# A change to a kernel

A Trainium2 kernel in raw Bass. Each change is traced through the code before it is run; then its result is given, and at the end why.

## The inputs

From the reference program:

~~~python
kernel_name = 'mk_vit_tower_cls_d1_tok_img1024_r4_9cdd1b'
~~~

The reference program's inputs, by name, type and shape:

~~~text
x: float32 [64, 3, 96, 96]
cls_tok: float32 [1, 1, 256]
L0_tok_pixel_masks: float32 [4, 1, 168, 168]
L0_tok_conv_w: float32 [256, 3, 14, 14]
L0_tok_class_emb: float32 [256]
L0_tok_la_ln_q_g: float32 [256]
L0_tok_la_ln_q_b: float32 [256]
L0_tok_la_wq: float32 [256, 256]
L0_tok_la_ln_kv_g: float32 [256]
L0_tok_la_ln_kv_b: float32 [256]
L0_tok_la_wkv: float32 [256, 512]
L0_tok_la_proj_w: float32 [256, 256]
L0_tok_la_proj_b: float32 [256]
L0_tok_ga_ln_q_g: float32 [256]
L0_tok_ga_ln_q_b: float32 [256]
L0_tok_ga_wq: float32 [256, 256]
L0_tok_ga_ln_kv_g: float32 [256]
L0_tok_ga_ln_kv_b: float32 [256]
L0_tok_ga_wkv: float32 [256, 512]
L0_tok_ga_proj_w: float32 [256, 256]
L0_tok_ga_proj_b: float32 [256]
L0_tok_mod_w: float32 [256, 256]
L0_tok_mod_b: float32 [256]
L0_attn_Wq: float32 [256, 128]
L0_attn_Wk: float32 [256, 32]
L0_attn_Wv: float32 [256, 64]
L0_attn_Wp: float32 [256, 256]
L0_attn_bp: float32 [256]
L0_ffn_gate_w: float32 [256, 8]
L0_ffn_gate_up_w: float32 [8, 256, 1024]
L0_ffn_down_w: float32 [8, 512, 256]
~~~

## The kernel

This version passes the check below. Parts that the changes do not touch are left out, as marked.

~~~python
from contextlib import ExitStack
import numpy as np
import concourse.bass as bass
import concourse.mybir as mybir
from concourse.alu_op_type import AluOpType as ALU
F32 = mybir.dt.float32
F32R = mybir.dt.float32r
ACT = mybir.ActivationFunctionType
AX = mybir.AxisListType
P = 128
B = 64
PATCH, GRID = 14, 6
KC = 3 * PATCH * PATCH
KCH = [(k * P, min(P, KC - k * P)) for k in range(-(-KC // P))]
C = 256
CC = C // P
NW = 9
TILES = 2 * NW
GT = 3
GROUPS = TILES // GT
HL, DL = 8, 32
T = 6
# ... lines 23 to 25 left out
E, F = 8, 512
FQ = F // P
RT = 3
ROWS = RT * P
EPS = 1e-5
HI, LO = 0, 1
PRODUCTS = [(HI, HI), (HI, LO), (LO, HI)]
COL_TILES = (2, 0, 1)
OUT_BANKS = ((2, 4), (0, 7), (1, 2))
FIRST = B - 2
NCOL = 3 * P - FIRST
SOFT = 11
VSTEPS = 5
# ... lines 39 to 41 left out
TOKENS = [(1, 2), (3, 4), (0, 5)]
BLOCKS = [(0, 3), (3, 5), (5, 6)]
PAIR_AT = [0]
for _i0, _i1 in BLOCKS:
    PAIR_AT.append(PAIR_AT[-1] + (_i1 - _i0) * _i1)
PAIRS = PAIR_AT[-1]
# ... lines 48 to 54 stand in the diff
        out[name] = (at, width)
        at += width
    return out, at
TOK_W, TOK_N = columns([
    ("wkv", CC * 2 * C), ("wq", CC * C), ("kv_g", CC), ("kv_b", CC), ("q_g", CC), ("q_b", CC),
    ("gq_g", CC), ("gq_b", CC), ("gkv_g", CC), ("gkv_b", CC), ("proj", CC * C), ("gwq", CC * C),
    ("gwkT", CC * C), ("gwv", CC * C), ("gproj", CC * C), ("mod", CC * C)])
TOK_FIRST = TOK_W["proj"][0]
ATT_W, ATT_N = columns([("qkv", CC * (QW + KW + VW)), ("wp", CC * C), ("gate", CC * E)])
CON_W, CON_N = columns([("ident", P), ("alibi", PAIRS * HS), ("headmask", CC * HL), ("expand", C),
                        ("earlier", E * E), ("later", E * E)])
BIAS_W, BIAS_N = columns([("proj_b", C), ("mod_b", C), ("bp", C)])
# ... lines 67 to 73 stand in the diff
KV_BANKS = 4
RED_BANK = (2, 0)
QUERY_BANK = (3, 0)
LOT_BANK = (2, 4)
LO_BANK = (3, 5)
ROW_BANK = (6, 7, 5)
# ... lines 80 to 93 stand in the diff
SPLIT_N = max(2 * 2 * len(KCH) * GT * P + 2 * len(KCH) * C + 2 * 2 * CC * GT * P + 2 * CC * 2 * C,
              FQ * 2 * FFN_A + 2 * 2 * FQ * FFN_B + 2 * 2 * FQ * ROWS + 2 * CC * ROWS)
def tower_kernel(nc, xa, xb, conv_w, tok_w, att_w, consts, biases, rows, ffn_w, out):
    ctx = ExitStack()
    with ctx:
# ... lines 99 to 134 left out
        loT = sb("loT", [P, 2, CC, P])
# ... lines 136 to 138 left out
        clsT = sb("clsT", [P, CC])
# ... lines 140 to 144 left out
        gsc = sb("gsc", [P, 4, HL])
        gexr = sb("gexr", [P, 2, HL])
        gm = sb("gm", [P, HL])
        gsub = sb("gsub", [P, 4, HL])
        gexp = sb("gexp", [P, 4, HL])
        gsum = sb("gsum", [P, HL])
        grec = sb("grec", [P, HL])
# ... lines 152 to 178 left out
        gsplit = sb("gsplit", [P, 2, CC, E], F32R)
# ... lines 180 to 185 left out
        aws, bws, hids, ms = carve(split[:, :], (FQ, 2, FFN_A), (2, 2, FQ * FFN_B), (2, 2 * FQ, ROWS), (2, CC, ROWS))
        (hT,) = carve(tok[:, 0:CC * 3 * C], (T, CC, 2, B))
# ... lines 188 to 190 left out
        inn, acc, midn, ctxT = carve(pe_rows[:, :, :, :].rearrange("p w n c -> p (w n c)"),
# ... lines 192 to 197 left out
        bank = [ctx.enter_context(nc.psum_tensor(f"bank{i}", [P, 512], F32)) for i in range(8)]
# ... lines 199 to 208 left out
        wqkv, wp, gate = w_att("qkv"), w_att("wp"), w_att("gate")
# ... lines 210 to 216 left out
        filled = [sem(f"filled{i}") for i in range(8)]
        drained = [sem(f"drained{i}") for i in range(8)]
# ... lines 219 to 222 left out
        gate_hi, gate_split, m_hi = sem("gate_hi"), sem("gate_split"), sem("m_hi")
        a_hi, a_split, b_hi, b_split = sem("a_hi"), sem("a_split"), sem("b_hi"), sem("b_split")
        hid_hi, hid_split, hid_zero = sem("hid_hi"), sem("hid_split"), sem("hid_zero")
# ... lines 226 to 237 left out
        vprod_step = sem("vprod_step")
        pool_values, dve_values = sem("pool_values"), sem("dve_values")
# ... lines 240 to 243 left out
        gexp_done, gstep = sem("gexp_done"), sem("gstep")
# ... lines 245 to 249 left out
        att_step, aexp_done = [sem(f"att_step{k}") for k in range(3)], [sem(f"aexp_done{k}") for k in range(3)]
# ... lines 251 to 254 left out
        def wait_free(eng, b, name):
            n = FILLS[b].index(name)
            if n:
                eng.wait_ge(drained[b], n)
        def wait_full(eng, b, name):
            eng.wait_ge(filled[b], FILLS[b].index(name) + 1)
        def wait_copied(eng, b, name):
            eng.wait_ge(drained[b], FILLS[b].index(name) + 1)
# ... lines 263 to 274 left out
        def spread(ap, axis, n):
            ap = ap.unsqueeze(axis)
            shape = list(ap.shape)
            shape[axis] = n
            return ap.broadcast_to(shape)
# ... lines 280 to 293 left out
        def token_values(eng, i, j0=0, j1=None):
            j1 = i + 1 if j1 is None else j1
            (k, i0, i1), = [(k, *ends) for k, ends in enumerate(BLOCKS) if ends[0] <= i < ends[1]]
            x = PAIR_AT[k] + (i - i0) * i1
            return eng.tensor_tensor(pv[:, pv_at[i] + j0:pv_at[i] + j1, :].rearrange("p j (h e) -> p j h e", e=DV),
                                     v6[:, j0:j1, :, :].rearrange("p j a (g e) -> p j (a g) e", e=DV),
                                     spread(p6[:, x + j0:x + j1, :], 3, DV), ALU.mult)
# ... lines 301 to 342 left out
        def _(pe):
            def conv(i):
# ... lines 345 to 394 left out
            def two_chunk(b, name, lhs, rhs):
# ... lines 396 to 398 left out
                mm.then_inc(filled[b], 1)
# ... lines 400 to 405 left out
            def keys_values(i):
# ... lines 407 to 410 left out
                wait_free(pe, b, f"kv{i}")
# ... lines 412 to 416 left out
                mm.then_inc(filled[b], 1)
            def class_column():
                wait_normed(pe, "class")
                wait_free(pe, 1, "clsT")
                for c in range(CC):
                    mm = pe.transpose(bank[1][:, 2 * c:2 * c + 2], crow[0:2, c * P:(c + 1) * P], ident[0:2, 0:2])
                mm.then_inc(filled[1], 1)
            def class_query():
                pe.wait_ge(cls_step, 1)
                wait_free(pe, 1, "gq")
                for m in range(CC):
                    for c in range(CC):
                        mm = pe.matmul(bank[1][:, m:m + 1], gwq[:, c, m * P:(m + 1) * P], clsT[:, c:c + 1],
                                       start=(c == 0), stop=(c == CC - 1))
                mm.then_inc(filled[1], 1)
            def class_keys():
                pe.wait_ge(cls_step, 2)
                wait_free(pe, 1, "u")
                for m in range(CC):
                    for c in range(CC):
                        mm = pe.matmul(bank[1][:, m * HL:(m + 1) * HL], gwkT[:, c, m * P:(m + 1) * P], gqblk[:, c, :],
# ... lines 438 to 444 stand in the diff
            def class_values_mean():
                wait_free(pe, 7, "gwv_mean")
                pe.wait_ge(tok_rest_in, 16)
                for m in range(CC):
                    for c in range(CC):
# ... lines 450 to 454 left out
                mm.then_inc(filled[7], 1)
            def first_aggregate():
                pe.wait_ge(vsum_step, 2)
                for c in range(CC):
                    turn(c, "agg0", [vprod[:, 0, c * P:(c + 1) * P]])
# ... lines 460 to 468 stand in the diff
                            mm.then_inc(filled[c], 1)
            def local_begin(wt):
                pe.wait_ge(redb_done, wt + 1)
                if wt == 0:
                    wait_copied(pe, 3, "turn5")
                else:
                    wait_copied(pe, 5, f"kv{TILES - 1}")
# ... lines 476 to 482 left out
            def local_columns(wt):
                pe.wait_ge(lo_copied, wt + 1)
                turn(LOT_BANK[wt], f"loT{wt}", [lor[:, wt, c * P:(c + 1) * P] for c in range(CC)])
            def patch_begin(wt):
                wait_free(pe, ROW_BANK[wt], f"wp{wt}")
                pe.wait_ge(bias_in, 64)
                pe.matmul(bank[ROW_BANK[wt]][:, 0:C], ident, brow("mod_b"), start=True, stop=False)
            def patch_rows(wt):
                wait_copied(pe, LOT_BANK[wt], f"loT{wt}")
                for c in range(CC):
                    mm = pe.matmul(bank[ROW_BANK[wt]][:, 0:C], loT[:, wt, c, :], mod[:, c, :], start=False, stop=(c == CC - 1))
                mm.then_inc(h_full, 1)
            def global_scores(wt):
                wait_copied(pe, LOT_BANK[wt], f"loT{wt}")
                if wt == 0:
                    wait_copied(pe, 1, "u_mean")
# ... lines 499 to 501 left out
                if wt == 1:
                    mm.then_inc(filled[3], 1)
            def global_values():
                wait_free(pe, 4, "gv")
                wait_copied(pe, 7, "gwv_mean")
# ... lines 507 to 509 left out
                mm.then_inc(filled[4], 1)
# ... lines 511 to 528 left out
            def out_begin(j):
                wait_normed(pe, f"in{j}")
                pe.wait_ge(residual_done, j + 1)
                pe.matmul(bank[ROW_BANK[j]][:, 0:C], ident, acc[:, j, :], start=True, stop=False)
# ... lines 533 to 575 left out
            def qkv(name, part=None):
                b, tokens = QKV[name]
                wait_free(pe, b, name)
                w = QW + KW + VW
                for n, t in enumerate(tokens):
                    if part in (None, n):
                        for c in range(CC):
                            mm = pe.matmul(bank[b][:, n * w:(n + 1) * w], hT[:, t, c, :, :].rearrange("p s b -> p (s b)"),
                                           wqkv[:, c, :], start=(c == 0), stop=(c == CC - 1))
                if part in (None, len(tokens) - 1):
                    mm.then_inc(filled[b], 1)
            def tile_qkv(j, name, part=None):
                wait_copied(pe, 2, f"in{j}")
                qkv(name, part)
            def turn_context(k, b):
                i0, i1 = BLOCKS[k]
                wait_free(pe, b, f"ctx{k}")
                for n, t in enumerate([t for t in CTX_ORDER if i0 <= t < i1]):
                    for j in range(t + 1):
                        mm = pe.matmul(bank[b][:, n * P:(n + 1) * P], pv[:, pv_at[t] + j, :], ident, start=(j == 0), stop=(j == t))
                mm.then_inc(filled[b], 1)
            def out_proj(j, copied):
                b = ROW_BANK[j]
                for cb, name in copied:
                    wait_copied(pe, cb, name)
                n = CTX_ORDER.index(TOKENS[j][0])
                for half in range(2):
                    mm = pe.matmul(bank[b][:, 0:C], ctxT[:, half, n:n + 2, :].rearrange("p t b -> p (t b)"), wp[:, half, :],
                                   start=False, stop=(half == 1))
                mm.then_inc(filled[b], 1)
            def turn_mid(j, b):
                wait_normed(pe, f"mid{j}")
                turn(b, f"mid{j}", [midn[:, j, c * P:(c + 1) * P] for c in range(CC)])
            def router(j, b):
                wait_copied(pe, b, f"mid{j}")
                n = COL_TILES.index(j)
                for c in range(CC):
                    for m, (px, pw) in enumerate(PRODUCTS):
                        mm = pe.matmul(bank[2][:, j * E:(j + 1) * E], ms[:, px, c, n * P:(n + 1) * P], gsplit[:, pw, c, :],
                                       start=(c == 0 and m == 0), stop=(c == CC - 1 and m == 2))
                return mm
# ... lines 617 to 625 stand in the diff
            patch_begin(0)
            patch_rows(0)
# ... lines 628 to 646 stand in the diff
            turn_in(2)
            tile_qkv(1, "qkv1", 1)
# ... lines 649 to 675 stand in the diff
                    pe.wait_ge(silu_done, n - 1)
                    pe.wait_ge(hid_done, n - 1)
                for half, b, ready in ((0, q % 2, gate_ready), (1, 5 + q % 2, up_ready)):
                    for c in range(CC):
                        for m, (pw, px) in enumerate(PRODUCTS):
                            a = (half * CC + c) * P
                            mm = pe.matmul(bank[b][:, 0:NCOL], aws[:, q, pw, a:a + P], ms[:, px, c, FIRST:ROWS],
                                           start=(c == 0 and m == 0), stop=(c == CC - 1 and m == 2))
                    mm.then_inc(ready, 1)
            def down(s, e):
                pe.wait_ge(b_split, FQ * (e + 1))
                for i, (j, b) in enumerate(OUT_BANKS):
                    pe.wait_ge(acc_done, RT * e + i + 1)
                    a = COL_TILES.index(j) * P
                    for q in range(FQ):
                        if i == 0:
                            pe.wait_ge(hid_split, FQ * e + q + 1)
                        for m, (px, pw) in enumerate(PRODUCTS):
                            mm = pe.matmul(bank[b][:, 0:C], hids[:, px, s * FQ + q, a:a + P],
# ... lines 695 to 706 left out
            for b in (0, 1, 5, 6):
                pe.wait_ge(drained[b], len(FILLS[b]))
            pe.wait_ge(hid_zero, 1)
            gate_up(0, 0)
            gate_up(1, 1)
            for _, b in OUT_BANKS:
                pe.wait_ge(drained[b], len(FILLS[b]))
# ... lines 714 to 717 left out
        def _(act):
# ... lines 719 to 743 left out
            def weights_scaled():
                wait_full(act, 6, "bv")
                for c in range(CC):
                    cols = slice(2 * c * C, 2 * (c + 1) * C)
                    ins = act.activation(w_tok("wkv")[:, cols], w_tok("wkv")[:, cols], ACT.Identity,
                                         scale=w_tok("kv_g")[:, c:c + 1])
# ... lines 750 to 783 left out
            def normalise(dst, src, name):
                act.wait_ge(nmr_done, SHIFTED.index(name) + 1)
                k = LNS.index(name)
                return act.activation(dst, src, ACT.Identity, scale=rstd[:, k, 0:1], bias=nmr[:, k:k + 1])
# ... lines 788 to 791 left out
            def residual_copy(j):
                b = ROW_BANK[j]
                wait_full(act, b, f"wp{j}")
                wait_normed(act, f"mid{j}")
                act.copy(acc[:, j, :], bank[b][:, 0:C]).then_inc(drained[b], 1)
# ... lines 797 to 808 left out
            def copy_pair(b, name, dst):
                wait_full(act, b, name)
                act.copy(dst[:, :, :].rearrange("p c n -> p (c n)"), bank[b][:, 0:2 * P]).then_inc(drained[b], 1)
            def window_exp(wt):
                act.wait_ge(soft_step, SOFT * wt + 8)
                act.activation(pr[:, wt, :, :], scs[:, wt, :, :], ACT.Exp, scale=C ** -0.5).then_inc(exp_done, 1)
# ... lines 815 to 863 left out
            wait_full(act, CONV_BANK[TILES - 1], f"conv{TILES - 1}")
            weights_hi(0, 0, 16)
            act.wait_ge(att_in, 16)
            act.copy(hT[:, 0, :, :, :].rearrange("p c s b -> p c (s b)"), spread(tokT[:, :], 2, P)).then_inc(tok_cols, 1)
            keys_values_copy(5)
            def hT_copy(j):
# ... lines 870 to 874 left out
                ins.then_inc(drained[2], 1)
            def qkv_copy(name):
                b, tokens = QKV[name]
                ts = slice(tokens[0], tokens[-1] + 1)
                wait_full(act, b, name)
                w = QW + KW + VW
                got = bank[b][:, 0:len(tokens) * w].rearrange("p (t n) -> p t n", n=w)
                act.copy(q6[0:B, ts, :], got[0:B, :, 0:QW // 2])
                act.copy(q6[B:P, ts, :], got[B:P, :, QW // 2:QW])
                act.copy(k6[:, ts, :, :], spread(got[:, :, QW:QW + KW], 2, 2))
                act.copy(v6[:, ts, :, :], spread(got[:, :, QW + KW:w], 2, 2)).then_inc(drained[b], 1)
            def attention_exp(k):
                act.wait_ge(att_step[k], 4)
                pairs = slice(PAIR_AT[k], PAIR_AT[k + 1])
                act.activation(p6[:, pairs, :], s6c[:, pairs, :], ACT.Exp).then_inc(aexp_done[k], 1)
            def context_copy(k, b):
                i0, i1 = BLOCKS[k]
                slots = [n for n, t in enumerate(CTX_ORDER) if i0 <= t < i1]
                wait_full(act, b, f"ctx{k}")
                act.copy(ctxT[:, :, slots[0]:slots[-1] + 1, :].rearrange("p s t b -> p t s b"),
                         bank[b][:, 0:len(slots) * P].rearrange("p (t s b) -> p t s b", s=2, b=B)).then_inc(drained[b], 1)
            def experts_input_hi(j, b):
                n = COL_TILES.index(j)
                wait_full(act, b, f"mid{j}")
# ... lines 899 to 947 stand in the diff
                n = FQ * e + q
                act.wait_ge(gate_ready, n + 1)
                act.activation(sg[:, q % 2, :], bank[q % 2][:, 0:NCOL], ACT.Silu).then_inc(silu_done, 1)
                if not (last and s == 1 and q + AHEAD_A >= FQ):
                    nxt = q + AHEAD_A >= FQ
                    slot = (s + nxt) % 2
                    loads = 16 * (pair + 1 + (s + nxt) // 2)
                    weights_hi(slot, (q + AHEAD_A) % FQ, loads if (q + AHEAD_A) % FQ == 0 else None)
                act.wait_ge(hid_done, n + 1)
                act.copy(hids[:, HI, s * FQ + q, FIRST:ROWS], hidf[:, q % 2, :]).then_inc(hid_hi, 1)
            with act.Fori(0, E // 2 - 1) as pair:
                for s in range(2):
                    for q in range(FQ):
                        chunk(2 * pair + s, s, q, pair, False)
# ... lines 962 to 970 left out
        def _(pool):
            pool.memset(mean_w[:, :], 1.0 / C).then_inc(mean_w_done, 1)
            pool.wait_ge(init_done, 1)
            def reciprocal_root(name, n, parts=P):
                k = LNS.index(name)
                pool.wait_ge(veps_done, k + 1)
                pool.tensor_tensor(rstd[0:parts, k, 0:n], veps[0:parts, k, 0:n], mhalf[0:parts, 0:n], ALU.pow).then_inc(rstd_done, 1)
            def negative_mean(name):
                k = LNS.index(name)
                pool.wait_ge(rstd_done, k + 1)
                pool.tensor_scalar(nmr[:, k:k + 1], mv[:, k, 0, 0:1], rstd[:, k, 0:1], -1.0, ALU.mult, ALU.mult).then_inc(nmr_done, 1)
            def window_sum(g):
                wt, first = divmod(GT * g, NW)
                for j in range(GT):
# ... lines 985 to 987 left out
                    for k in ((i - 1, i) if n == 1 else (i,)):
                        wait_copied(pool, CONV_BANK[k], f"conv{k}")
# ... lines 990 to 994 left out
                if first + GT == NW:
                    pool.wait_ge(sum_step, wt * NW + NW - 1)
                    pool.tensor_scalar(red[:, wt, :], redsum[:, wt, :], 1.0 / NW, 0.0, ALU.mult, ALU.add).then_inc(sum_step, 1)
            def with_proj_bias(wt):
                pool.wait_ge(sum_step, NW * (wt + 1))
                pool.tensor_tensor(redb[:, wt, :], red[:, wt, :], brow("proj_b"), ALU.add).then_inc(redb_done, 1)
            def values(i):
                token_values(pool, i).then_inc(pool_values, 1)
# ... lines 1003 to 1009 left out
            pool.tensor_tensor(both_halves[:, :], ident[:, 0:B], ident[:, B:P], ALU.add).then_inc(halves_done, 1)
# ... lines 1011 to 1013 left out
            reciprocal_root("conv3", GT)
            reciprocal_root("red0", 1)
            with_proj_bias(0)
            window_sum(4)
            reciprocal_root("conv4", GT)
            reciprocal_root("class", 1, 2)
            window_sum(5)
            reciprocal_root("conv5", GT)
            reciprocal_root("red1", 1)
            with_proj_bias(1)
            def weights_lo(q):
                pool.wait_ge(a_hi, q + 1)
                pool.tensor_tensor(aws[:, q, LO, :], a_raw[:, 0, q, :], aws[:, q, HI, :].bitcast(F32),
                                   ALU.subtract).then_inc(a_split, 1)
            def residual(j):
                pool.wait_ge(h_copied, j + 1)
                pool.tensor_tensor(acc[:, j, :], acc[:, j, :], brow("bp"), ALU.add).then_inc(residual_done, 1)
            pool.wait_ge(vprod_step, VSTEPS)
            for n in range(1, GT):
# ... lines 1033 to 1067 stand in the diff
                                   bws[:, s, HI, q * C:(q + 1) * C].bitcast(F32), ALU.subtract).then_inc(b_split, 1)
            with pool.Fori(0, E // 2) as pair:
                for s in range(2):
                    for q in range(FQ):
                        down_lo(s, q, FQ * (2 * pair + s) + q)
        @block.vector
        def _(dve):
            def moments(name, rows, parts=P):
                k = LNS.index(name)
# ... lines 1077 to 1086 left out
            def normalise(name, rows, outs, parts=P):
                k = LNS.index(name)
                dve.wait_ge(rstd_done, k + 1)
                for j, (r, o) in enumerate(zip(rows, outs)):
                    ins = dve.tensor_scalar(o, r, mv[0:parts, k, j, 0:1], rstd[0:parts, k, j:j + 1], ALU.subtract, ALU.mult)
                if name in NORMED:
                    ins.then_inc(normed_done, 1)
                return ins
# ... lines 1095 to 1097 left out
            def group_moments(g):
                for i in range(GT * g, GT * (g + 1)):
                    wait_copied(dve, CONV_BANK[i], f"conv{i}")
                moments(f"conv{g}", group_rows(g))
            def window_mean(wt):
                dve.wait_ge(sum_step, NW * (wt + 1))
# ... lines 1104 to 1107 left out
            def position_scores(n):
                i = NW + n
                wait_copied(dve, 4 + i % KV_BANKS, f"kv{i}")
# ... lines 1111 to 1143 left out
            def value_sums(wt, k, step):
                dve.wait_ge(vprod_step, step)
                value_sum(dve, k).then_inc(vprod_step, 1)
# ... lines 1147 to 1152 left out
            def residual_moments(j):
                b = ROW_BANK[j]
                wait_full(dve, b, f"wp{j}")
                moments(f"mid{j}", [bank[b][:, 0:C]])
# ... lines 1157 to 1165 left out
            def conv_weights_lo(k, n):
                dve.wait_ge(cw_hi, k + 1)
                dve.tensor_tensor(cws[0:n, LO, k, :], cw_raw[0:n, k, :], cws[0:n, HI, k, :].bitcast(F32),
                                  ALU.subtract).then_inc(cw_split, 1)
            def first_patches_lo(k, n):
                cols = slice(k * GT * P, (k + 1) * GT * P)
                dve.wait_ge(x0_hi, k + 1)
                dve.tensor_tensor(xs[0:n, 0, LO, cols], x_raw[0:n, 0, k, :], xs[0:n, 0, HI, cols].bitcast(F32),
                                  ALU.subtract).then_inc(x0_split, 1)
            def turned_lo(g):
                for c in range(CC):
                    dve.wait_ge(turned_hi, CC * g + c + 1)
                    cols = slice(c * GT * P, (c + 1) * GT * P)
                    dve.tensor_tensor(lns[:, g % 2, LO, cols], bank[2 + c][:, 0:GT * P], lns[:, g % 2, HI, cols].bitcast(F32),
                                      ALU.subtract).then_inc(drained[2 + c], 1)
            def weights_centred():
                wait_full(dve, 7, "wkv_mean")
# ... lines 1183 to 1185 left out
                ins.then_inc(drained[7], 1)
                wait_full(dve, 6, "bv")
                dve.tensor_copy(bv[:, :], bank[6][:, 0:CC]).then_inc(drained[6], 1)
                wait_copied(dve, 7, "wkv_mean")
                dve.tensor_copy(wkvs[:, HI, :], w_tok("wkv")).then_inc(wkv_step, 1)
                dve.wait_ge(wkv_step, 1)
                dve.tensor_tensor(wkvs[:, LO, :], w_tok("wkv"), wkvs[:, HI, :].bitcast(F32),
                                  ALU.subtract).then_inc(wkv_split, 1)
            def class_values_centred():
                wait_full(dve, 7, "gwv_mean")
                dve.tensor_copy(bvg[:, :], bank[7][:, C:C + CC])
                for c in range(CC):
                    ins = dve.tensor_tensor(gwvc[:, c, :], gwvc[:, c, :], bank[7][:, 0:C], ALU.subtract)
                ins.then_inc(drained[7], 1)
# ... lines 1200 to 1203 left out
            group_moments(0)
            patches_lo(2)
            weights_centred()
            turned_lo(0)
            group_moments(1)
# ... lines 1209 to 1216 stand in the diff
            group_moments(4)
            patches_lo(5)
            dve.wait_ge(con_in, 32)
            moments("class", [crow[0:2, :]], 2)
            turned_lo(3)
            window_scores(0, 0)
            normalise("class", [crow[0:2, :]], [crow[0:2, :]], 2)
# ... lines 1224 to 1229 left out
            wait_full(dve, 1, "clsT")
            both_rows = bank[1][:, 0:2 * CC].rearrange("p (c r) -> p r c", r=2)
            dve.tensor_copy(tokT[:, :], both_rows[:, 1, :])
            dve.tensor_tensor(clsm[:, :], both_rows[:, 0, :], w_tok("gq_g"), ALU.mult).then_inc(drained[1], 1)
            wait_copied(dve, 1, "clsT")
            dve.tensor_tensor(clsT[:, :], clsm[:, :], w_tok("gq_b"), ALU.add).then_inc(cls_step, 1)
# ... lines 1236 to 1241 left out
            wait_full(dve, 1, "gq")
            dve.tensor_scalar(gqc[:, :], bank[1][:, 0:CC], C ** -0.5, None, ALU.mult).then_inc(drained[1], 1)
            wait_copied(dve, 1, "gq")
            dve.tensor_tensor(gqblk[:, :, :], const("headmask").rearrange("p (c h) -> p c h", c=CC),
                              spread(gqc[:, :], 2, HL), ALU.mult).then_inc(cls_step, 1)
# ... lines 1247 to 1249 left out
            dve.tensor_tensor(u[:, :, :], bank[1][:, 0:CC * HL].rearrange("p (c h) -> p c h", c=CC),
                              spread(w_tok("gkv_g"), 2, HL), ALU.mult).then_inc(drained[1], 1)
# ... lines 1252 to 1258 left out
            def att_wait(k, n):
                dve.wait_ge(att_step[k], n)
            def att_dots(k):
                i0, i1, pairs = block_of(k)
                dve.wait_ge(qk_dve, k + 1)
                dve.tensor_reduce(s6[:, pairs, :].rearrange("p x h -> p (x h)"), qk[:, pairs, :].rearrange("p x (h d) -> p (x h) d", d=DQ),
                                  AX.X, ALU.add).then_inc(att_step[k], 1)
            def att_scores(k):
                i0, i1, pairs = block_of(k)
                att_wait(k, 1)
                dve.scalar_tensor_tensor(s6b[:, pairs, :].rearrange("p x h -> p (x h)"), s6[:, pairs, :].rearrange("p x h -> p (x h)"),
                                         DQ ** -0.5, const("alibi")[:, PAIR_AT[k] * HS:PAIR_AT[k + 1] * HS],
                                         ALU.mult, ALU.add).then_inc(att_step[k], 1)
                att_wait(k, 2)
                dve.tensor_reduce(m6[:, i0:i1, :], s6b[:, pairs, :].rearrange("p (i j) h -> p i h j", j=i1), AX.X,
                                  ALU.max).then_inc(att_step[k], 1)
                att_wait(k, 3)
                dve.tensor_tensor(s6c[:, pairs, :].rearrange("p (i j) h -> p i j h", j=i1),
                                  s6b[:, pairs, :].rearrange("p (i j) h -> p i j h", j=i1),
                                  spread(m6[:, i0:i1, :], 2, i1), ALU.subtract).then_inc(att_step[k], 1)
            def att_weights(k):
                i0, i1, pairs = block_of(k)
                dve.wait_ge(aexp_done[k], 1)
                p = p6[:, pairs, :].rearrange("p (i j) h -> p i j h", j=i1)
                dve.tensor_reduce(d6[:, i0:i1, :], p6[:, pairs, :].rearrange("p (i j) h -> p i h j", j=i1), AX.X,
                                  ALU.add).then_inc(att_step[k], 1)
                att_wait(k, 5)
                dve.reciprocal(r6[:, i0:i1, :], d6[:, i0:i1, :]).then_inc(att_step[k], 1)
                att_wait(k, 6)
                dve.tensor_tensor(p, p, spread(r6[:, i0:i1, :], 2, i1), ALU.mult).then_inc(att_step[k], 1)
            def values(i):
                token_values(dve, i).then_inc(dve_values, 1)
            def experts_input_lo(j, b):
                n = COL_TILES.index(j)
                dve.wait_ge(m_hi, j + 1)
                dve.tensor_tensor(ms[:, LO, :, n * P:(n + 1) * P], bank[b][:, 0:2 * P].rearrange("p (c n) -> p c n", c=CC),
                                  ms[:, HI, :, n * P:(n + 1) * P].bitcast(F32), ALU.subtract).then_inc(drained[b], 1)
            wait_full(dve, 1, "u_mean")
            dve.tensor_tensor(uc[:, :, :], u[:, :, :], spread(bank[1][:, 0:HL], 1, CC), ALU.subtract).then_inc(drained[1], 1)
# ... lines 1298 to 1303 stand in the diff
            wait_full(dve, 1, "agg1")
            dve.tensor_scalar(aggT[:, 1, :], bank[1][:, 0:P], bv[:, 1:2], None, ALU.add).then_inc(drained[1], 1)
            local_moments(1)
            wait_full(dve, 3, "gs")
# ... lines 1308 to 1331 stand in the diff
            wait_full(dve, 1, "gagg")
            dve.tensor_tensor(gaggT[:, :, :].rearrange("p c (s b) -> p c s b", s=2),
                              spread(bank[1][:, 0:CC * B].rearrange("p (c b) -> p c b", c=CC), 2, 2),
                              spread(spread(bvg[:, :], 2, 2), 3, B), ALU.add).then_inc(drained[1], 1)
# ... lines 1336 to 1366 stand in the diff
                                  ALU.subtract).then_inc(a_split, 1)
            def down_hi(s, q):
                dve.tensor_copy(bws[:, s, HI, q * C:(q + 1) * C], b_raw[:, s, q, :]).then_inc(b_hi, 1)
            wait_full(dve, 2, "router")
            dve.tensor_copy(lg[:, :, :].rearrange("p r e -> p (r e)"), bank[2][:, 0:RT * E]).then_inc(drained[2], 1)
            wait_copied(dve, 2, "router")
            dve.tensor_reduce(rmax[:, :], lg[:, :, :], AX.X, ALU.max).then_inc(route_step, 1)
            dve.wait_ge(route_step, 1)
            dve.tensor_tensor(lsub[:, :, :], lg[:, :, :], spread(rmax[:, :], 2, E), ALU.subtract).then_inc(route_step, 1)
            dve.tensor_tensor(ge[:, :, :, :], spread(lg[:, :, :], 2, E), spread(lg[:, :, :], 3, E), ALU.is_ge).then_inc(route_step, 1)
            dve.tensor_tensor(gt[:, :, :, :], spread(lg[:, :, :], 2, E), spread(lg[:, :, :], 3, E), ALU.is_gt).then_inc(route_step, 1)
            dve.wait_ge(route_step, 4)
            pairs = "p r e f -> p r (e f)"
            dve.tensor_tensor(ge2[:, :, :, :].rearrange(pairs), ge[:, :, :, :].rearrange(pairs),
                              spread(const("earlier"), 1, RT), ALU.mult).then_inc(route_step, 1)
            dve.tensor_tensor(gt2[:, :, :, :].rearrange(pairs), gt[:, :, :, :].rearrange(pairs),
                              spread(const("later"), 1, RT), ALU.mult).then_inc(route_step, 1)
# ... lines 1384 to 1386 left out
            dve.tensor_reduce(rank[:, :, :], both[:, :, :, :], AX.X, ALU.add).then_inc(route_step, 1)
# ... lines 1388 to 1391 left out
            dve.tensor_tensor(rtop[:, :, :], rexp[:, :, :], top[:, :, :], ALU.mult).then_inc(route_step, 1)
            dve.wait_ge(route_step, 10)
            dve.tensor_reduce(rsum[:, :], rtop[:, :, :], AX.X, ALU.add).then_inc(route_step, 1)
            dve.wait_ge(route_step, 11)
            dve.reciprocal(rrec[:, :], rsum[:, :]).then_inc(route_step, 1)
            dve.wait_ge(route_step, 12)
            dve.tensor_tensor(wgt[:, :, :], rtop[:, :, :], spread(rrec[:, :], 2, E), ALU.mult).then_inc(acc_done, RT)
            def accumulate(e):
                dve.wait_ge(acc_done, RT * (e + 1))
                for i, (j, b) in enumerate(OUT_BANKS):
                    dve.wait_ge(down_done, RT * e + i + 1)
                    scale = wgt[:, j, e:e + 1] if isinstance(e, int) else wgt[:, j, bass.ds(e, 1)]
                    dve.scalar_tensor_tensor(acc[:, j, :], bank[b][:, 0:C], scale,
                                             acc[:, j, :], ALU.mult, ALU.add).then_inc(acc_done, 1)
# ... lines 1406 to 1490 left out
~~~

## The check

Each version is built for the chip and then run in the instruction-level simulator with its race detector on. The run must end, and the outputs must be finite and agree with the reference within bounds. A version can fail by a data race, a semaphore race, a deadlock, NaN or inf, wrong values, a read of memory that it has not written, or a refusal by the build. The simulator fills memory that was never written with NaN and refuses most reads of bytes that still belong to an earlier tile.

## Change 1, to the kernel above

~~~diff
--- before.py
+++ after.py
@@ -48,7 +48,7 @@
 SHARE = 2
 ATT = 7
 CTX_ORDER = (1, 2, 0, 5, 3, 4)
-QKV = {"qkv_cls": (3, (0,)), "qkv0": (0, (1, 2)), "qkv1": (1, (3, 4)), "qkv_pool": (4, (5,))}
+QKV = {"qkv_cls": (7, (0,)), "qkv0": (0, (1, 2)), "qkv1": (1, (3, 4)), "qkv_pool": (4, (5,))}
 def columns(items):
     at, out = 0, {}
     for name, width in items:
@@ -67,7 +67,7 @@
 FFN_A, FFN_B = CC * 2 * P, C
 FFN_N = FQ * (FFN_A + FFN_B)
 LNS = ["conv0", "conv1", "conv2", "conv3", "red0", "conv4", "class", "conv5", "red1",
-       "pool0", "in0", "pool1", "in1", "in2", "mid0", "mid1", "mid2"]
+       "pool0", "in0", "pool1", "in1", "in2", "mid0", "mid2", "mid1"]
 NORMED = ["red0", "class", "red1", "in2", "mid2"]
 ACT_NORMED = ["in0", "in1", "mid0", "mid1"]
 SHIFTED = ACT_NORMED
@@ -80,14 +80,14 @@
 CONV_BANK = [*range(GT)] + [(i + 1) % 2 for i in range(GT, TILES)]
 FILLS = [
     [f"conv{i}" for i in range(TILES) if CONV_BANK[i] == 0] + ["redT1", "q1", "agg0", "agg1", "qkv0"],
-    [f"conv{i}" for i in range(TILES) if CONV_BANK[i] == 1] + ["clsT", "gq", "u", "u_mean", "agg0", "agg1", "gagg", "qkv1", "ctx2", "mid2"],
+    [f"conv{i}" for i in range(TILES) if CONV_BANK[i] == 1] + ["clsT", "gq", "u", "agg0", "u_mean", "agg1", "gagg", "qkv1", "ctx2", "mid2"],
     [f"conv{i}" for i in range(TILES) if CONV_BANK[i] == 2] + ["turn0", "turn1", "turn2", "redT0", "turn3", "turn4", "turn5",
                                                             "loT0", "in0", "in1", "in2", "router"],
-    ["turn0", "turn1", "turn2", "q0", "turn3", "turn4", "turn5", "gs", "qkv_cls", "ctx0", "mid0"],
+    ["turn0", "turn1", "turn2", "q0", "turn3", "turn4", "turn5", "gs", "ctx0", "mid0"],
     [f"kv{i}" for i in range(0, TILES, KV_BANKS)] + ["loT1", "gv", "qkv_pool", "ctx1", "mid1"],
     [f"kv{i}" for i in range(1, TILES, KV_BANKS)] + ["wp2"],
     ["bv"] + [f"kv{i}" for i in range(2, TILES, KV_BANKS)] + ["wp0"],
-    ["wkv_mean", "gwv_mean"] + [f"kv{i}" for i in range(3, TILES, KV_BANKS)] + ["wp1"],
+    ["wkv_mean", "gwv_mean"] + [f"kv{i}" for i in range(3, TILES, KV_BANKS)] + ["qkv_cls", "wp1"],
 ]
 RAW_X = 3
 RAW_N = max(RAW_X * len(KCH) * GT * P + len(KCH) * C, 2 * FFN_N)
@@ -438,7 +438,7 @@
                                        start=(c == 0), stop=(c == CC - 1))
                 mm.then_inc(filled[1], 1)
             def class_keys_mean():
-                wait_copied(pe, 1, "u")
+                wait_free(pe, 1, "u_mean")
                 for c in range(CC):
                     mm = pe.matmul(bank[1][:, 0:HL], mean_w[:, :], u[:, c, :], start=(c == 0), stop=(c == CC - 1))
                 mm.then_inc(filled[1], 1)
@@ -460,9 +460,9 @@
             def second_aggregate():
                 for c in range(CC):
                     wait_free(pe, c, "agg1")
-                for n in range(NW):
+                for n in (*range(GT), *range(2 * GT, NW)):
                     if n % GT == 0:
-                        pe.wait_ge(vprod_step, VSTEPS + 1 + n // GT)
+                        pe.wait_ge(vprod_step, VSTEPS + (4 if n else 3))
                     for c in range(CC):
                         mm = pe.matmul(bank[c][:, 0:P], vprod[:, n, c * P:(c + 1) * P], ident, start=(n == 0), stop=(n == NW - 1))
                         if n == NW - 1:
@@ -617,9 +617,9 @@
             def keep_clock(b, n):
                 for _ in range(n):
                     pe.matmul(bank[b][:, 0:C], ident, wp[:, 0, :], start=True, stop=True)
-            class_keys_mean()
             first_aggregate()
             local_begin(0)
+            class_keys_mean()
             local_rows(0)
             local_begin(1)
             local_columns(0)
@@ -628,19 +628,19 @@
             global_scores(0)
             pe.wait_ge(att_in, 16)
             pe.wait_ge(tok_cols, 1)
+            qkv("qkv_cls")
             second_aggregate()
-            patch_begin(1)
             local_rows(1)
             turn_in(0)
             local_columns(1)
+            patch_begin(1)
             global_scores(1)
-            qkv("qkv_cls")
+            patch_rows(1)
             global_values()
-            patch_rows(1)
+            tile_qkv(0, "qkv0", 0)
             global_aggregate()
             class_begin()
             class_rows()
-            tile_qkv(0, "qkv0", 0)
             turn_in(1)
             tile_qkv(0, "qkv0", 1)
             tile_qkv(1, "qkv1", 0)
@@ -649,27 +649,30 @@
             tile_qkv(2, "qkv_pool")
             out_begin(0)
             out_begin(1)
+            out_begin(2)
+            wait_copied(pe, 0, "qkv0")
+            keep_clock(0, 8)
             pe.wait_ge(pool_values, BLOCKS[0][1])
             turn_context(0, 3)
             out_proj(0, [(3, "ctx0")])
+            pe.wait_ge(dve_values, 1)
             pe.wait_ge(pool_values, BLOCKS[0][1] + 1)
-            pe.wait_ge(dve_values, 1)
+            turn_context(2, 1)
+            out_proj(2, [(3, "ctx0"), (1, "ctx2")])
+            pe.wait_ge(pool_values, BLOCKS[0][1] + 2)
+            pe.wait_ge(dve_values, 2)
             turn_context(1, 4)
-            pe.wait_ge(dve_values, 2)
-            pe.wait_ge(pool_values, BLOCKS[0][1] + 2)
-            turn_context(2, 1)
             out_proj(1, [(4, "ctx1")])
-            out_begin(2)
-            out_proj(2, [(3, "ctx0"), (1, "ctx2")])
             turn_mid(0, 3)
+            turn_mid(2, 1)
             pe.wait_ge(gate_split, 1)
             wait_free(pe, 2, "router")
             router(0, 3)
+            keep_clock(0, 2)
+            router(2, 1)
             turn_mid(1, 4)
-            turn_mid(2, 1)
-            router(1, 4)
-            keep_clock(3, 2)
-            router(2, 1).then_inc(filled[2], 1)
+            keep_clock(0, 2)
+            router(1, 4).then_inc(filled[2], 1)
             def gate_up(q, n):
                 pe.wait_ge(a_split, n + 1)
                 if not (isinstance(n, int) and n < 2):
@@ -899,49 +902,50 @@
                 act.copy(ms[:, HI, :, n * P:(n + 1) * P], bank[b][:, 0:2 * P].rearrange("p (c n) -> p c n", c=CC)).then_inc(m_hi, 1)
             for c in range(CC):
                 aggregate_copy(0, c)
+            window_exp(1)
             local_copy(0)
-            window_exp(1)
             copy_pair(LOT_BANK[0], "loT0", loT[:, 0, :, :])
             weights_hi(0, 1, None)
             weights_hi(0, 2, None)
+            act.copy(gsplit[:, HI, :, :], gate).then_inc(gate_hi, 1)
+            qkv_copy("qkv_cls")
             h_copy(0)
-            act.copy(gsplit[:, HI, :, :], gate).then_inc(gate_hi, 1)
             aggregate_copy(1, 0)
             in_normalise(0)
             local_copy(1)
+            copy_pair(LOT_BANK[1], "loT1", loT[:, 1, :, :])
             hT_copy(0)
-            copy_pair(LOT_BANK[1], "loT1", loT[:, 1, :, :])
-            act.wait_ge(gstep, 3)
+            act.wait_ge(gstep, 2)
             act.activation(gexp[:, :, :], gsc[:, :, :], ACT.Exp).then_inc(gexp_done, 1)
             act.wait_ge(gexp_done, 1)
             for wt in range(2):
                 k = LNS.index(f"pool{wt}")
                 ins = act.activation(gexr[:, wt, :], gexp[:, wt, :], ACT.Identity, scale=rstd[:, k, 0:1])
             ins.then_inc(gexp_done, 1)
-            qkv_copy("qkv_cls")
             h_copy(1)
             in_normalise(1)
             h_copy(2)
             hT_copy(1)
             qkv_copy("qkv0")
+            copy_pair(2, "in2", hT[:, T - 1, :, :, :].rearrange("p c s b -> p c (s b)"))
             qkv_copy("qkv1")
             qkv_copy("qkv_pool")
             attention_exp(0)
             down_hi(0)
+            attention_exp(2)
             attention_exp(1)
             context_copy(0, 3)
-            attention_exp(2)
             down_hi(1)
+            context_copy(2, 1)
+            context_copy(1, 4)
             mid_normalise(0)
-            context_copy(1, 4)
-            context_copy(2, 1)
             experts_input_hi(0, 3)
             residual_copy(0)
+            experts_input_hi(2, 1)
+            residual_copy(2)
             mid_normalise(1)
             experts_input_hi(1, 4)
             residual_copy(1)
-            experts_input_hi(2, 1)
-            residual_copy(2)
             act.wait_ge(route_step, 2)
             act.activation(rexp[:, :, :], lsub[:, :, :], ACT.Exp).then_inc(rexp_done, 1)
             def chunk(e, s, q, pair, last):
@@ -1033,35 +1037,34 @@
                 pool.wait_ge(vsum_step, n - 1) if n > 1 else None
                 pool.tensor_tensor(vprod[:, 0, :], vprod[:, 0, :], vprod[:, n, :], ALU.add).then_inc(vsum_step, 1)
             pool.tensor_copy(acc[0:B, 2, :], clsb[0:B, :])
+            wait_full(pool, 4 + (TILES - 1) % KV_BANKS, f"kv{TILES - 1}")
+            pool.memset(hids[:, :, :, 0:FIRST].bitcast(F32), 0.0).then_inc(hid_zero, 1)
             reciprocal_root("pool0", 1)
             reciprocal_root("in0", 1)
             negative_mean("in0")
             residual(0)
             reciprocal_root("pool1", 1)
-            weights_lo(0)
-            weights_lo(1)
+            for q in range(GT):
+                weights_lo(q)
+            pool.wait_ge(gate_hi, 1)
+            pool.tensor_tensor(gsplit[:, LO, :, :], gate, gsplit[:, HI, :, :].bitcast(F32), ALU.subtract).then_inc(gate_split, 1)
             reciprocal_root("in1", 1)
             negative_mean("in1")
             residual(1)
             reciprocal_root("in2", 1)
             residual(2)
-            wait_full(pool, 4 + (TILES - 1) % KV_BANKS, f"kv{TILES - 1}")
-            pool.memset(hids[:, :, :, 0:FIRST].bitcast(F32), 0.0).then_inc(hid_zero, 1)
-            weights_lo(2)
-            pool.wait_ge(gate_hi, 1)
-            pool.tensor_tensor(gsplit[:, LO, :, :], gate, gsplit[:, HI, :, :].bitcast(F32), ALU.subtract).then_inc(gate_split, 1)
             pool.wait_ge(att_step[0], ATT)
             for t in (1, 2, 0):
                 values(t)
+            pool.wait_ge(att_step[2], ATT)
+            token_values(pool, 5, 0, SHARE).then_inc(pool_values, 1)
             pool.wait_ge(att_step[1], ATT)
             values(3)
-            pool.wait_ge(att_step[2], ATT)
-            token_values(pool, 5, 0, SHARE).then_inc(pool_values, 1)
             reciprocal_root("mid0", 1)
             negative_mean("mid0")
+            reciprocal_root("mid2", 1)
             reciprocal_root("mid1", 1)
             negative_mean("mid1")
-            reciprocal_root("mid2", 1)
             def down_lo(s, q, n):
                 pool.wait_ge(b_hi, n + 1)
                 pool.tensor_tensor(bws[:, s, LO, q * C:(q + 1) * C], b_raw[:, s, q, :],
@@ -1209,8 +1212,8 @@
             group_moments(2)
             patches_lo(3)
             turned_lo(1)
+            class_values_centred()
             group_moments(3)
-            class_values_centred()
             patches_lo(4)
             turned_lo(2)
             window_mean(0)
@@ -1298,6 +1301,7 @@
             window_weights(1)
             value_products(1, 0)
             value_products(1, 1)
+            value_sums(1, 1, VSTEPS + 2)
             value_products(1, 2)
             local_moments(0)
             row_moments(0)
@@ -1308,24 +1312,24 @@
             wait_rstd(dve, "pool1")
             k = LNS.index("pool0")
             pair = rstd[:, k:LNS.index("pool1") + 1:LNS.index("pool1") - k, 0]
-            dve.tensor_tensor(gsc[:, 0:2, :], bank[3][:, 0:2 * HL].rearrange("p (w h) -> p w h", h=HL),
-                              spread(pair, 2, HL), ALU.mult).then_inc(drained[3], 1)
+            gs = bank[3][:, 0:2 * HL].rearrange("p (w h) -> p w h", h=HL)
+            scale = spread(pair, 2, HL)
+            dve.tensor_tensor(gsc[:, 0:2, :], gs, scale, ALU.mult)
+            dve.tensor_tensor(gsc[0:B, 2:4, :], gs[B:P], scale[B:P], ALU.mult)
+            dve.tensor_tensor(gsc[B:P, 2:4, :], gs[0:B], scale[0:B], ALU.mult).then_inc(drained[3], 1)
             wait_copied(dve, 3, "gs")
-            dve.tensor_copy(gsc[0:B, 2:4, :], gsc[B:P, 0:2, :])
-            dve.tensor_copy(gsc[B:P, 2:4, :], gsc[0:B, 0:2, :]).then_inc(gstep, 1)
+            dve.tensor_reduce(gm[:, :], gsc[:, :, :].rearrange("p r h -> p h r"), AX.X, ALU.max).then_inc(gstep, 1)
             dve.wait_ge(gstep, 1)
-            dve.tensor_reduce(gm[:, :], gsc[:, :, :].rearrange("p r h -> p h r"), AX.X, ALU.max).then_inc(gstep, 1)
-            dve.wait_ge(gstep, 2)
             dve.tensor_tensor(gsc[:, :, :], gsc[:, :, :], spread(gm[:, :], 1, 4), ALU.subtract).then_inc(gstep, 1)
             dve.wait_ge(gexp_done, 1)
             dve.tensor_reduce(gsum[:, :], gexp[:, :, :].rearrange("p r h -> p h r"), AX.X, ALU.add).then_inc(gstep, 1)
+            dve.wait_ge(gstep, 3)
+            dve.reciprocal(grec[:, :], gsum[:, :]).then_inc(gstep, 1)
             dve.wait_ge(gstep, 4)
-            dve.reciprocal(grec[:, :], gsum[:, :]).then_inc(gstep, 1)
-            dve.wait_ge(gstep, 5)
             dve.wait_ge(gexp_done, 2)
             dve.tensor_tensor(gatt[:, :, :], gexr[:, :, :], spread(grec[:, :], 1, 2), ALU.mult).then_inc(gstep, 1)
             wait_full(dve, 4, "gv")
-            dve.wait_ge(gstep, 6)
+            dve.wait_ge(gstep, 5)
             dve.tensor_tensor(gprod[:, :, :].rearrange("p w (h d) -> p (w h) d", d=DL), bank[4][:, :].rearrange("p (x d) -> p x d", d=DL),
                               spread(gatt[:, :, :].rearrange("p w h -> p (w h)"), 2, DL), ALU.mult).then_inc(drained[4], 1)
             row_moments(1)
@@ -1336,31 +1340,29 @@
             row_moments(2)
             dve.wait_ge(h_copied, RT)
             normalise("in2", [bank[ROW_BANK[2]][:, 0:C]], [inn[:, 2, :]])
-            wait_full(dve, 2, "in2")
-            dve.tensor_copy(hT[:, T - 1, :, :, :].rearrange("p c s b -> p (c s b)"), bank[2][:, 0:2 * P]).then_inc(drained[2], 1)
             attention_products(dve, 0, ("qkv_cls", "qkv0")).then_inc(qk_dve, 1)
             att_dots(0)
             att_scores(0)
             attention_products(dve, 1, ("qkv_cls", "qkv0", "qkv1")).then_inc(qk_dve, 1)
-            att_dots(1)
-            att_scores(1)
             attention_products(dve, 2, ("qkv_pool", "qkv1")).then_inc(qk_dve, 1)
             att_dots(2)
             att_scores(2)
             att_weights(0)
+            att_dots(1)
+            att_scores(1)
+            att_weights(2)
+            att_wait(2, ATT)
+            token_values(dve, 5, SHARE, T).then_inc(dve_values, 1)
             att_weights(1)
             att_wait(1, ATT)
             values(4)
-            att_weights(2)
-            att_wait(2, ATT)
-            token_values(dve, 5, SHARE, T).then_inc(dve_values, 1)
             residual_moments(0)
+            residual_moments(2)
+            normalise("mid2", [bank[ROW_BANK[2]][:, 0:C]], [midn[:, 2, :]])
             experts_input_lo(0, 3)
             residual_moments(1)
-            residual_moments(2)
-            normalise("mid2", [bank[ROW_BANK[2]][:, 0:C]], [midn[:, 2, :]])
+            experts_input_lo(2, 1)
             experts_input_lo(1, 4)
-            experts_input_lo(2, 1)
             def weights_lo(slot, q, n):
                 dve.wait_ge(a_hi, n + 1)
                 dve.tensor_tensor(aws[:, q, LO, :], a_raw[:, slot, q, :], aws[:, q, HI, :].bitcast(F32),
~~~

### Trace

1. The diff, hunk by hunk.
 - `QKV`: `qkv_cls` goes from bank 3 to bank 7.
 - `LNS`: `mid2` now precedes `mid1`, which affects the counts of `veps_done` and `rstd_done`.
 - `FILLS`: bank 1 places `agg0` before `u_mean`. Bank 3 loses `qkv_cls`. Bank 7 gains it before `wp1`.
 - `class_keys_mean` waits for bank 1 free.
 - `second_aggregate` skips rows 3 to 5 and uses new `vprod_step` values.
 - PE order: the mean moves after `first_aggregate`, `qkv_cls` and `patch_begin(1)` move, the contexts run 0, 2, 1, and the turns and routers also run 0, 2, 1.
 - ACT order: `window_exp(1)`, the gate copy, `qkv_cls`, `in2` (a new `copy_pair`), and the mid stages as 0, 2, 1.
 - Pool order: the `hids` memset is early, the shared values of token 5 come before token 3, and `mid2` comes before `mid1`.
 - DVE: `class_values_centred` is earlier, one `value_sums` is added, `gsc` is built from PSUM with `gstep` renumbered, and blocks and mids are reordered.

2. Bank 1 and the new `u_mean` place. PE issues `agg0`, then `u_mean`, which matches `FILLS`. `wait_free(pe, 1, "u_mean")` needs the `agg0` copy, done by ACT's `aggregate_copy(0, c)`, which stands ahead of `window_exp(1)`. The `u` drain comes earlier still in the list. Does DVE block it? `agg0` needs `vsum_step` 2 from Pool after `vprod_step` VSTEPS. The window 0 products stand in lines left out, and nothing printed puts them after DVE's `u_mean` wait. No cycle is visible.

3. `vprod_step` by hand, VSTEPS = 5: products (1,0) give 6, (1,1) give 7, the sum waits 7 and gives 8, and (1,2) gives 9. PE waits 5+3 = 8 at n = 0 and 5+4 = 9 at n = 6. Rows used are 0,1,2,6,7,8, with start at 0 and stop at 8. This fits if `value_sum(dve, 1)` folds rows 3..5 into 0..2; its body is left out, but window 0's five steps are consistent with that.

4. Bank 7. `qkv_cls` waits for the drain of `kv15`. `patch_begin(1)` uses `wait_free(.., "wp1")`, which now needs the `qkv_cls` copy. ACT issues that copy before `h_copy(0)`, and PE issues the fill before `second_aggregate`. Neither side waits on the other's later work. Whether `q6`, `k6` and `v6` share bytes with window buffers is in left-out lines. In bank 3, `ctx0` now waits for the `gs` drain, by DVE.

5. `gsc`. Inputs are `gs[B:P]` (PSUM, start partition 64) and `scale[B:P]` (SBUF, start 64), and the output starts at 0. Only one tensor input is in PSUM and only one in SBUF, so the Trainium skill's VectorE rule on two SBUF inputs in different quadrants is not touched. Shapes are [64, 2, 8] on all sides. The values equal the old cross copies. `gstep` runs: max 1, subtract 2 (ACT waits 2), sum 3, reciprocal 4, `gatt` 5 (DVE waits 5). The counts agree.

6. Pool memset of `hids`. The region is 8192 to 14336 of `split`, over old `cws`, `lns` and part of `wkvs` (ending at 15360). The wait on `kv17` travels with it, and the key/value matmuls are the last printed readers. Pool's `weights_lo(0..2)` needs `a_hi` 3, which ACT raises before the gate copy and before `h_copy(0)`, so Pool is not stuck there.

7. Attention order. `pool_values` runs 1,2,3 for block 0, then 4 for token 5's share, then 5 for token 3. `dve_values` runs 1 for token 5, then 2 for token 4. PE waits 4 and 1 before context 2, and 5 and 2 before context 1. `out_proj(2)` takes slots 2:4 of `CTX_ORDER` (tokens 0 and 5), covered by ctx0 and ctx2. `copy_pair(2, "in2", ..)` replaces DVE's copy, with one `drained[2]` increment as before. `keep_clock(0, 8)` follows `wait_copied(pe, 0, "qkv0")`, and `agg1` drained before that.

8. Layer norms. DVE's moments run mid0, mid2, mid1 and Pool's roots run mid0, mid2, mid1, matching `LNS`. `nmr_done` keeps mid0 then mid1, matching `SHIFTED`.

9. Does `m_hi` survive the reorder? ACT now runs `experts_input_hi(0, 3)`, `(2, 1)`, `(1, 4)`, each with `.then_inc(m_hi, 1)`. So tile 2's high part brings `m_hi` to 2 and tile 1's brings it to 3. The unchanged DVE line is `dve.wait_ge(m_hi, j + 1)`. For `experts_input_lo(0, 3)` it waits 1, which is met. For `experts_input_lo(2, 1)` it waits 3, so it needs tile 1's high part as well.

10. Following that need. The third increment is ACT's `experts_input_hi(1, 4)`, after `wait_full(act, 4, "mid1")`. Only PE's `turn_mid(1, 4)` fills that. PE's printed order is `turn_mid(0, 3)`, `turn_mid(2, 1)`, `router(0, 3)`, `keep_clock(0, 2)`, `router(2, 1)`, `keep_clock`-free step to `turn_mid(1, 4)`. `router(2, 1)` opens with `wait_copied(pe, 1, "mid2")`, i.e. `drained[1]` at the full length of `FILLS[1]`. The last of those increments is the `.then_inc(drained[b], 1)` of `experts_input_lo(2, 1)` itself; ACT's high copy raises only `m_hi`.

11. Could something else break the ring? Before the change PE issued `turn_mid(1, 4)` and `turn_mid(2, 1)` ahead of both routers, and the order was 0, 1, 2, so j + 1 was the true count. Now the ring is: DVE lo(2) waits `m_hi` 3, ACT hi(1) waits `filled[4]` for mid1, PE `turn_mid(1)` stands behind `router(2)`, and `router(2)` waits for DVE lo(2). DVE's later `experts_input_lo(1, 4)` (waiting only 2) stands behind lo(2). No other printed increment of `m_hi` or drain of `mid2` exists, and every queue issues in order, so no timing escapes it.

12. Reaching that point: DVE passes `residual_moments(2)`, `normalise("mid2")`, lo(0) and `residual_moments(1)`, none of which needs mid1's turn. ACT passes `residual_copy(2)` (needs `mid2` normed, done by DVE) and `mid_normalise(1)`. All three engines then stop.

13. Weighing. The ring in steps 9 to 11 is certain on every schedule. Unseen aliasing of `q6`, `k6` and `v6` is only a possibility and has no printed support. The forecast is a deadlock among DVE, ACT and PE at the tile 2 expert input, before the router finishes.

Verdict before the run: it deadlocks (chance of passing: 3 in 100).

### Result

The version deadlocked.

~~~text
DeadlockException: Deadlock detected!
simulate(): machine quiescent with 31 timeline(s) still parked — deadlock:
  core 0 I-1711: parked on SemWait { wait: SyncWait { sync_type: semaphore, id: 104, ant_name: Some("filled4"), wait_mode: sem_ge_imm, wait_value: Some(10), wait_reg: None }, receive_overhead_ns: 8 }
  core 0 I-1996: parked on SemWait { wait: SyncWait { sync_type: semaphore, id: 130, ant_name: Some("b_hi"), wait_mode: sem_ge_reg, wait_value: None, wait_reg: Some("Pool_tmp_1993") }, receive_overhead_ns: 35 }
  core 0 I-2433: parked on SemWait { wait: SyncWait { sync_type: semaphore, id: 127, ant_name: Some("m_hi"), wait_mode: sem_ge_imm, wait_value: Some(3), wait_reg: None }, receive_overhead_ns: 7 }
[cut]
~~~

## Trying a fix

Step 9 found it: I-2433's `m_hi` 3 is the `j + 1` wait of `experts_input_lo(2, 1)`, and I-1711's `filled4` 10 is `mid1`, tenth in `FILLS[4]`. I-1996's `b_hi` is Pool's `down_lo`; the rest is cut. The wait must count 0, 2, 1.

~~~diff
--- before.py
+++ after.py
@@ -1294,5 +1294,5 @@
             def experts_input_lo(j, b):
                 n = COL_TILES.index(j)
-                dve.wait_ge(m_hi, j + 1)
+                dve.wait_ge(m_hi, (0, 2, 1).index(j) + 1)
                 dve.tensor_tensor(ms[:, LO, :, n * P:(n + 1) * P], bank[b][:, 0:2 * P].rearrange("p (c n) -> p c n", c=CC),
                                   ms[:, HI, :, n * P:(n + 1) * P].bitcast(F32), ALU.subtract).then_inc(drained[b], 1)
~~~

The waits become 1, 2 and 3 for tiles 0, 2 and 1, matching ACT's issue order, so tile 2's low part can drain `mid2`, `router(2, 1)` can run and `turn_mid(1, 4)` follows. Each wait still covers its own high part. The count adds no new race. What remains is a fault hidden by the stop, such as left-out buffer sharing around the moved copies or values; that is the main doubt, and it weighs moderately. Chance of passing: 82 in 100.

The patched version passed the check.

The run confirms that the stop came from this count: with only the one `wait_ge` altered, the program ends and its outputs agree; it was not run on a chip. The patch cures the fault, adds no order beyond each tile's own high part, and gives up none of the 0, 2, 1 order. Restoring 0, 1, 2 in the queues would also fit `j + 1`, but would undo part of the change. The other hunks were not tested alone.

## Why change 1 failed

The deciding rule is in the code: a threshold below the position of its increment does not cover that producer, and one above it also waits for a later producer, which deadlocks when that producer stands behind the waiter's own output. Before the change the high parts ran 0, 1, 2, so `j + 1` was right.

On a chip (not run) this would hang too, since the Trainium skill lists unsatisfiable semaphore waits as a cause of hangs.

The trace in hindsight. The forecast was right, and steps 9 to 11 decided it. Steps 2, 3 and 4 rest partly on left-out lines: the bodies of `aggregate_copy` and `value_sum`, and the placing of `q6`, `k6` and `v6`. The patched version passes with the step 3 skip of rows 3 to 5, the `gsc` cross products of step 5 and the early memset of step 6 all unchanged, so those doubts close for the simulator.

To carry over. When a change reorders the producers that raise one counting semaphore, recompute each consumer threshold taken from an item's index, and look for a later producer that stands behind the consumer's own output.
